# A change to a kernel

A Trainium2 kernel in raw Bass. Each change is traced through the code before it is run; then its result is given, and at the end why.

## The inputs

From the reference program:

~~~python
kernel_name = 'mk_xattn_ffn_d4_seqx_r8_530e8c'
~~~

The reference program's inputs, by name, type and shape:

~~~text
x: float32 [4, 256, 256]
itok_BxS_13_99985: int32 [4, 256]
ctx_2048: float32 [4, 256, 256]
L0_ffn_w1: float32 [682, 256]
L0_ffn_w3: float32 [682, 256]
L0_ffn_w2: float32 [256, 682]
L1_xattn_w: float32 [256]
L1_xattn_u: float32 [256]
L1_ffn_gate_weight: float32 [64, 256]
L1_ffn_inv_mapping: int32 [8, 8]
L1_ffn_mask_up_W: float32 [8, 256, 8]
L1_ffn_gate_W: float32 [8, 176, 256]
L1_ffn_gate_qa: float32 [8, 8, 8, 256]
L1_ffn_gate_qb: float32 [8, 8, 176, 8]
L1_ffn_gate_scale: float32 [8, 176]
L1_ffn_up_W: float32 [8, 176, 256]
L1_ffn_up_qa: float32 [8, 8, 8, 256]
L1_ffn_up_qb: float32 [8, 8, 176, 8]
L1_ffn_up_scale: float32 [8, 176]
L1_ffn_down_W: float32 [8, 256, 176]
L1_ffn_down_qa: float32 [8, 8, 8, 176]
L1_ffn_down_qb: float32 [8, 8, 256, 8]
L1_ffn_down_scale: float32 [8, 256]
L1_ffn_sh_gate_W: float32 [352, 256]
L1_ffn_sh_up_W: float32 [352, 256]
L1_ffn_sh_down_W: float32 [256, 352]
L2_xattn_Wq: float32 [256, 256]
L2_xattn_bq: float32 [256]
L2_xattn_Wkv: float32 [256, 512]
L2_xattn_bkv: float32 [512]
L2_xattn_Wp: float32 [256, 256]
L2_xattn_bp: float32 [256]
L2_ffn_w1: float32 [704, 256]
L2_ffn_w2: float32 [704, 256]
L2_ffn_w3: float32 [256, 704]
L3_xattn_Wq: float32 [256, 256]
L3_xattn_Wg: float32 [256, 256]
L3_xattn_bg: float32 [256]
L3_xattn_Wkv: float32 [512, 256]
L3_xattn_Wo: float32 [256, 256]
L3_ffn_gate_w: float32 [1024, 256]
L3_ffn_up_w: float32 [1024, 256]
L3_ffn_down_w: float32 [256, 1024]
~~~

## The kernel

This version passes the check below. Parts that the changes do not touch are left out, as marked.

~~~python
from contextlib import ExitStack
import math
import concourse.bass as bass
from concourse import mybir
ALU = mybir.AluOpType
ACT = mybir.ActivationFunctionType
AX = mybir.AxisListType
F32 = mybir.dt.float32
BF16 = mybir.dt.bfloat16
I32 = mybir.dt.int32
I16 = mybir.dt.int16
F16 = mybir.dt.float16
F32R = mybir.dt.float32r
P = 128
D = 256
KC = D // P
BATCH = 4
SEQ = 256
TOK = BATCH * SEQ
TT = TOK // P
HALF = 512
TH = TOK // HALF
TOKENS_PER_EXPERT = 12500 // 4
NF = 8
NK = 8
NR = 8
NE = NF * NK
# ... lines 28 to 31 left out
GATES = NE + NF
# ... lines 33 to 44 left out
def build(nc, a, out, stop=None):
# ... lines 46 to 49 left out
    with ExitStack() as ctx:
        def sb(name, shape, dt=F32):
            return ctx.enter_context(nc.sbuf_tensor(name, shape, dt))
        def sem(name):
            return ctx.enter_context(nc.semaphore(name))
        ps = ctx.enter_context(nc.psum_tensor("ps", [P, 8, 512], F32))
        x_t = sb("x_t", [P, KC, TOK])
        xn_t = sb("xn_t", [P, KC, TOK])
        xc = sb("xc", [P, TH, KC, HALF])
        sq = sb("sq", [P, KC, HALF])
# ... lines 60 to 63 left out
        act_buf = sb("act_buf", [P, 2, HALF])
        hid_buf = sb("hid_buf", [P, 2, HALF])
# ... lines 66 to 71 left out
        with nc.sbuf_tensor("arena", [P, ARENA * 256], F32) as arena:
            pass
        split_names = []
        def over_arena(words, at):
            name = f"arena_split{len(split_names)}"
            split_names.append(name)
            with ExitStack() as place:
                if at:
                    place.enter_context(nc.sbuf_tensor(name + "_before", [P, at], F32))
                return place.enter_context(nc.sbuf_tensor(name, [P, words], F32R))
        class Cut:
            def __init__(self, kb):
                self.at = int(kb * 256)
            def __call__(self, shape, dt=F32, parts=P):
                n = 1
                for s in shape:
                    n *= s
                words = n if dt in (F32, I32, F32R) else (n + 1) // 2
                if dt == F32R:
                    self.at = -(-self.at // 8) * 8
                    words = -(-words // 8) * 8
                    v = over_arena(words, self.at)[0:parts, 0:n]
                else:
                    v = arena[0:parts, self.at:self.at + words]
                self.at += words
                assert self.at <= ARENA * 256, self.at / 256
                if dt not in (F32, F32R):
                    v = v.bitcast(dt)
                if len(shape) > 1:
                    names = "abcd"[:len(shape)]
                    v = v.rearrange(f"p ({' '.join(names)}) -> p {' '.join(names)}",
                                    **{c: s for c, s in zip(names[1:], shape[1:])})
                return v
# ... lines 105 to 107 left out
        tid = c([TOK], I32)
# ... lines 109 to 116 left out
        c = Cut(0)
        xn_parts = {"l0": [c([KC, TOK], F32R) for _ in range(2)]}
        hid_parts = {"l0": c([3, 2, HALF], F32R)}
        assert c.at / 256 <= 34
        c = Cut(ARENA - 24 - 18)
# ... lines 122 to 126 left out
        c = Cut(75.5)
        w_l1 = [c([3, D]), c([3, D]), c([KC, H1])]
        wt_l1 = [c([KC, H1]), c([KC, H1]), c([3, D])]
        gw_nat = c([D])
# ... lines 131 to 147 stand in the diff
        assert c.at / 256 <= late_at
        c = Cut(45.0625)
        slots = []
        for _ in range(2):
            slots.append(dict(
# ... lines 153 to 161 left out
        tern_tmp2 = Cut(45.0625)([6 * D])
        c = Cut(0)
        wk = dict(w=c([KC]), u=c([KC]), **{n: c([KC, 2, SEQ + 1]) for n in ("o", "p", "q")},
# ... lines 165 to 175 stand in the diff
        moe.update(xe_parts=c([TH, 2, KC, HALF], F32R))
        part_weights(slots[0])
        assert c.at / 256 <= 45.25
        c = Cut(0)
# ... lines 180 to 182 left out
        q_s = c([HEADS, TOK], BF16)
        k_s = c([HEADS, TOK], BF16)
# ... lines 185 to 187 left out
        v_t = xc[:, :, :, :].rearrange("p h k t -> p (h k t)").rearrange("p (k t) -> p k t", k=KC)
        vn_t = sq[:, :, :].rearrange("p k t -> p (k t)").bitcast(BF16).rearrange("p (k t) -> p k t", k=KC)
# ... lines 190 to 227 left out
        c = Cut(0)
# ... lines 229 to 231 left out
        xq_t = c([KC, TOK])
        h_tok = c([2, H3])
        h_act = c([H3])
# ... lines 235 to 243 stand in the diff
        x_ready = sem("x_ready")
        ln_mean, ln_xc, ln_sq, ln_var, ln_sd, ln_diag, ln_rows, xn_ready = (sem(n) for n in (
            "ln_mean", "ln_xc", "ln_sq", "ln_var", "ln_sd", "ln_diag", "ln_rows", "xn_ready"))
        hid_ready, act_ready, gated, hid_used, y_ready = (sem(n) for n in (
            "hid_ready", "act_ready", "gated", "hid_used", "y_ready"))
        xn_high, xn_low, hid_high, hid_low = (sem(n) for n in ("xn_high", "xn_low", "hid_high", "hid_low"))
        tern_part, tern_sum = sem("tern_part"), sem("tern_sum")
        mx_step = sem("mx_step")
        exp_in, exp_out = sem("exp_in"), sem("exp_out")
        wk_d, wk_g, wk_decay, wk_in, wk_mix, wk_den, wk_inv = (sem(n) for n in (
# ... lines 254 to 265 stand in the diff
        vn_ready, vn_turned, v_copied = sem("vn_ready"), sem("vn_turned"), sem("v_copied")
        att_s, att_max, att_bias, att_exp, att_v, att_o_used, att_pe_turned, att_pe_copied = (
            sem(n) for n in ("att_s", "att_max", "att_bias", "att_exp", "att_v", "att_o_used", "att_pe_turned",
                             "att_pe_copied"))
        att_t = [sem(f"att_t{i}") for i in range(7)]
        att_rz = sem("att_rz")
        ot_turned, ot_copied, att_done = sem("ot_turned"), sem("ot_copied"), sem("att_done")
        lx_kv, lx_min_r, lx_exp_r, lx_kf, lx_v, lx_sum, lx_bd = (sem(n) for n in (
            "lx_kv", "lx_min_r", "lx_exp_r", "lx_kf", "lx_v", "lx_sum", "lx_bd"))
        lx_qg, lx_qmin_r, lx_act, lx_qf, lx_att, lx_or, lx_x = (sem(n) for n in (
            "lx_qg", "lx_qmin_r", "lx_act", "lx_qf", "lx_att", "lx_or", "lx_x"))
        xt_turned, xt_copied, xq_ready, xq_turned, xq_copied = (sem(n) for n in (
            "xt_turned", "xt_copied", "xq_ready", "xq_turned", "xq_copied"))
        res_copied = sem("res_copied")
        m_gu, m_act, m_mul, m_h, m_ht, m_htc, m_o, m_res = (sem(n) for n in (
            "m_gu", "m_act", "m_mul", "m_h", "m_ht", "m_htc", "m_o", "m_res"))
        stored = [sem("stored_even"), sem("stored_odd")]
# ... lines 283 to 347 left out
        def part_of(name, part):
            g0, g1 = marks[name]
# ... lines 350 to 387 left out
        l0 = std_ffn("l0", wt_l0, H0)
        l1 = std_ffn("l1", wt_l1, H1)
        l2 = std_ffn("l2", wt_l2, H2)
        unit = split_unit = 0
# ... lines 392 to 425 left out
        def tok(h):
            return slice(h * HALF, (h + 1) * HALF)
# ... lines 428 to 445 left out
        def _(sp):
            sp.dma_start(x_nat, a["x"].rearrange("b (c p) d -> p (b c) d", p=P)).then_inc(load["x"], 16)
            sp.dma_start(ctx_nat, a["ctx_2048"].rearrange("b (c p) d -> p (b c) d", p=P)).then_inc(load["ctx"], 16)
            sp.dma_start(tid, a["itok_BxS_13_99985"].rearrange("b s -> (b s)").partition_broadcast(P)
                         ).then_inc(load["tid"], 16)
            def rows_in(dst, src, s):
                full = src.shape[0] // P
                sp.dma_start(dst[:, 0:full, :], src[0:full * P, :].rearrange("(c p) d -> p c d", p=P)).then_inc(s, 16)
                if src.shape[0] % P:
                    sp.dma_start(dst[0:src.shape[0] % P, full, :], src[full * P:, :]).then_inc(s, 16)
            for w, n in zip(w_l0, ("L0_ffn_w1", "L0_ffn_w3", "L0_ffn_w2")):
                rows_in(w, a[n], load["l0"])
            for w, n in zip(w_l1, ("L1_ffn_sh_gate_W", "L1_ffn_sh_up_W", "L1_ffn_sh_down_W")):
                rows_in(w, a[n], load["l1"])
            sp.dma_start(gw_nat[0:NE, :], a["L1_ffn_gate_weight"]).then_inc(load["mu"], 16)
            for k in range(KC):
                sp.dma_start(mu_nat[:, k], a["L1_ffn_mask_up_W"][:, k * P:(k + 1) * P, :].rearrange("f p k -> p f k")
                             ).then_inc(load["mu"], 16)
            sp.dma_start(inv_row[0:NE], a["L1_ffn_inv_mapping"].rearrange("f k -> (f k)").partition_broadcast(NE)
                         ).then_inc(load["inv"], 16)
            for w, n in zip(w_l2, ("L2_ffn_w1", "L2_ffn_w2", "L2_ffn_w3")):
                rows_in(w, a[n], load["l2"])
            for w, n in zip(w_l3, ("L3_ffn_gate_w", "L3_ffn_up_w", "L3_ffn_down_w")):
                rows_in(w, a[n], load["l3"])
# ... lines 470 to 476 stand in the diff
                        ("L1_ffn_gate_W", "L1_ffn_gate_qb", "L1_ffn_gate_qa", "L1_ffn_gate_scale"),
                        ("L1_ffn_up_W", "L1_ffn_up_qb", "L1_ffn_up_qa", "L1_ffn_up_scale"))):
                    r0 = 64 * j
                    go(b["main"][:, j, :], a[w][f1, 0:P].rearrange("f p d -> p (f d)"))
                    go(b["rest"][r0:r0 + REST], a[w][f1, P:INNER].rearrange("f p d -> p (f d)"))
                    go(b["qa"][r0:r0 + 64], a[qa][f1].rearrange("f k r d -> (f k r) d"))
                    go(b["qb"][:, r0:r0 + 64].rearrange("p (k r) -> p k r", k=NK),
                       a[qb][f1, :, 0:P, :].rearrange("f k p r -> p (f k) r"))
                    go(b["qb_rest"][r0:r0 + REST, r0:r0 + 64].rearrange("p (k r) -> p k r", k=NK),
                       a[qb][f1, :, P:INNER, :].rearrange("f k p r -> p (f k) r"))
                    go(b["s_main"][:, j:j + 1], a[sc][f1, 0:P].rearrange("f p -> p f"), True)
                    go(b["s_rest"][r0:r0 + REST], a[sc][f1, P:INNER].rearrange("f p -> p f"), True)
                down = a["L1_ffn_down_W"][f1].rearrange("f (c p) d -> p (f c) d", p=P)
                go(b["d"][:, :, PACK:], down[:, :, 0:P])
                go(b["d"][:, :, 64:PACK], down[:, :, P:INNER])
                dqa = a["L1_ffn_down_qa"][f1].rearrange("f k r d -> (f k r) d")
                go(b["dqa"][0:64, PACK:], dqa[:, 0:P])
                go(b["dqa"][0:64, 64:PACK], dqa[:, P:INNER])
                for i in range(KC):
                    go(b["d"][:, i, 0:64].rearrange("p (k r) -> p k r", k=NK),
                       a["L1_ffn_down_qb"][f1, :, i * P:(i + 1) * P, :].rearrange("f k p r -> p (f k) r"))
                go(b["s_down"], a["L1_ffn_down_scale"][f1].rearrange("f (c p) -> p (f c)", p=P), True)
            sp.wait_ge(x_ready, 2 * LN["wkv"] + 2)
# ... lines 500 to 519 stand in the diff
                             allow_slow_non_contiguous=True).then_inc(load["l2x"], 16)
            sp.dma_start(att_small["bpp"], a["L2_xattn_bp"].rearrange("(k p) -> p k", p=P),
                             allow_slow_non_contiguous=True).then_inc(load["l2x"], 16)
            for u in range(UNITS):
                if by_pe(u):
                    continue
                sp.wait_ge(att_exp, u + 1)
                if u >= 8:
                    sp.wait_ge(att_v, u - 7)
                sp.dma_start_transpose(att_yt[:, u % 8].bitcast(BF16), att_y[:, u % 4, :].bitcast(BF16)
                                       ).then_inc(att_t[u % 8], 16)
            sp.wait_ge(x_ready, 2 * LN["l2"] + 2)
# ... lines 532 to 536 left out
            for t in range(TT):
                sp.wait_ge(m_res, t + 1)
                sp.dma_start(rows[t], res[:, t % 2, :]).then_inc(stored[t % 2], 16)
            for s in stored:
                sp.wait_ge(s, 16 * TT // 2)
        @block.gpsimd
        def _(pool):
            made = 0
            def step(ins):
                nonlocal made
                made += 1
                ins.then_inc(pool_step, 1)
                pool.wait_ge(pool_step, made)
# ... lines 550 to 552 left out
            step(pool.affine_select(out=ident[:, :], in_=ones[:, :], compare_op=ALU.is_equal, fill=0.0, base=0,
                                    pattern=[[-1, P]], channel_multiplier=1))
            step(pool.tensor_copy(ident_b[:, :], ident[:, :]))
            pool.sem_inc(const_ready, 1)
            hm = head_mask[:, :].rearrange("p (a b) -> p a b", a=P // HD)
            on = ones[:, :].rearrange("p (a b) -> p a b", a=P // HD)
            step(pool.affine_select(out=hm, in_=on, compare_op=ALU.is_ge, fill=0.0, base=0,
# ... lines 560 to 585 stand in the diff
                step(pool.memset(b["rest"], 0.0))
                step(pool.memset(b["qb_rest"], 0.0))
                step(pool.memset(b["dqa"], 0.0))
                step(pool.memset(b["s_rest"], 0.0))
            pool.sem_inc(slots_clear, 1)
        @block.tensor
        def _(pe):
            def mm(o, l, r, start, stop):
                return pe.matmul(o, l, r, start=start, stop=stop)
            def ln_mean_of(name, h):
# ... lines 596 to 598 left out
                if name == "l2x":
                    pe.wait_ge(moe_x, 2 * NF + h)
# ... lines 601 to 674 left out
            def ternary(n):
# ... lines 676 to 678 left out
                mm(ps[:, 7, 0:6], ones[:, :], tern_s[n - 1][:, 0:6], True, True).then_inc(tern_sum, 1)
# ... lines 680 to 703 left out
            def turn_first(f, s):
                b = slots[s]
                pe.wait_ge(moe_fixed, f + 1)
# ... lines 707 to 709 left out
                turned(P, 1, 256, b["dqa"][0:64, PACK:]).then_inc(moe_turn_a, 1)
# ... lines 711 to 713 left out
                last.then_inc(moe_turn_d, 1)
            def turn_second(f, s):
# ... lines 716 to 719 left out
                turned(P, 1, 384, b["qb_rest"][0:PACK]).then_inc(moe_turn_a, 1)
# ... lines 721 to 724 left out
                last.then_inc(moe_turn_d, 1)
# ... lines 726 to 732 left out
            def logits():
                pe.wait_ge(xn_ready, 2 * LN["l1"] + 2)
# ... lines 735 to 760 left out
            ffn(l1, norm_and_router)
            turn_first(0, 0)
            pe.wait_ge(rt_gt, 1)
            for t in range(TT):
                last = pe.transpose(ps[0:GATES, 6 + t // 4, (t % 4) * P:(t % 4 + 1) * P], rt["gt"][:, t, :], ident[:, :])
            last.then_inc(rt_gatest, 1)
            pe.wait_ge(moe_ev_act, 1)
            pe.wait_ge(moe_ev_dve, 1)
            turn_second(0, 0)
            pe.wait_ge(moe_ev_act, 2)
            pe.wait_ge(moe_ev_dve, 2)
# ... lines 772 to 795 stand in the diff
                    for i, j in ((0, 0), (0, 1), (1, 0)):
                        last = mm(o, w[:, i, k * m:(k + 1) * m], moe["xe_parts"][:, h, j, k, :],
                                  start and k == 0 and i == j, stop and k == KC - 1 and i == 1)
                return last
            def codes(f, s, h):
                n = f * 2 + h
                if h == 0:
                    pe.wait_ge(moe_ev_act, f * 2 + 1)
                    pe.wait_ge(moe_ev_dve, f * 2 + 1)
                pe.wait_ge(moe_xl, n + 1)
                in_parts(ps[:, 0, :], slots[s]["qaT"], h, True, True).then_inc(moe_a, 1)
            def inner(f, s, h, last_expert):
                n = f * 2 + h
                b, aw = slots[s], moe["aw"]
                if h == 0:
                    pe.wait_ge(moe_ev_act, f * 2 + 2)
                if h == 0:
                    pe.wait_ge(moe_ev_dve, f * 2 + 2)
                elif not last_expert:
                    pe.wait_ge(moe_ev_dve, f * 2 + 3)
# ... lines 816 to 818 left out
                pe.wait_ge(moe_aw, n + 1)
                mm(ps[:, 2, :], b["qbT"][0:64, :], aw[0:64, :], False, True).then_inc(moe_h, 1)
                mm(ps[:, 3, :], b["qbT"][64:128, :], aw[64:128, :], False, True).then_inc(moe_h, 1)
                mm(ps[0:PACK, 4, :], b["qb_restT"], aw, False, True).then_inc(moe_h, 1)
            def down_codes(f, s, h):
                n = f * 2 + h
                pe.wait_ge(moe_hg, n * 2 + 2)
                mm(ps[0:64, 2, :], slots[s]["dqaT"], moe["h"], True, False)
                mm(ps[0:64, 2, :], slots[s]["dqa_restT"][64:PACK, :], moe["pack"][64:PACK, :], False, True
                   ).then_inc(moe_ad, 1)
            def result_first(f, s, h):
                n = f * 2 + h
                pe.wait_ge(moe_x, n + 1)
                for o in range(KC):
                    mm(ps[:, 5 + o, :], slots[s]["dT"][:, o * P:(o + 1) * P], moe["h"], True, False)
            def result_second(f, s, h):
                n = f * 2 + h
                pe.wait_ge(moe_awd, n + 1)
                for o in range(KC):
                    last = mm(ps[:, 5 + o, :], slots[s]["packT"][0:PACK, o * P:(o + 1) * P], moe["pack"][0:PACK, :],
                              False, True)
                last.then_inc(moe_y, 1)
            def unit(f, s, h, final):
                ahead = (f, s, 1) if h == 0 else (f + 1, 1 - s, 0)
                inner(f, s, h, final)
# ... lines 844 to 850 stand in the diff
                if not final:
                    pe.wait_ge(moe_xe, f * 2 + (h + 2))
                    (turn_first, turn_second)[h](f + 1, 1 - s)
                result_first(f, s, h)
                if not final or h == 0:
                    codes(*ahead)
                else:
                    ln_var_of("l2x", 0)
# ... lines 859 to 869 stand in the diff
            pe.wait_ge(load["l2w"], 16 * 4)
            pe.wait_ge(xn_ready, 2 * LN["l2x"] + 1)
            for n in range(2 * TT):
# ... lines 873 to 887 left out
                mm(o, ones[0:1, :], row, False, True).then_inc(pj_ready, 1)
# ... lines 889 to 1030 left out
            def tokens_turned_back(src, h, done=None):
                for k in range(KC):
                    if done is not None:
                        pe.wait_ge(*done(2 * h + k))
# ... lines 1035 to 1097 left out
        def _(act):
            def ln_sq_of(name, h):
# ... lines 1100 to 1103 left out
                act.activation(ln_sq_tile(name, h), xc[:, h], ACT.Square).then_inc(ln_sq, 1)
# ... lines 1105 to 1109 left out
            def ln_high(name, h):
                if name in SPLIT:
                    act.wait_ge(xn_ready, 2 * LN[name] + h + 1)
                    act.activation(xn_parts[name][0][:, :, tok(h)], xn_t[:, :, tok(h)], ACT.Copy).then_inc(xn_high, 1)
# ... lines 1114 to 1203 left out
            ffn(l1, ACT.Silu, None, norm_and_router)
            def copy_first(f, s):
                b = slots[s]
                act.wait_ge(moe_turn_a, f * 2 + 1)
                act.activation(b["qaT"][:, 0, :], ps[:, 1, 0:256], ACT.Copy)
                act.activation(b["dqa_restT"][0:PACK], ps[0:PACK, 1, 320:384], ACT.Copy)
                act.activation(b["dqaT"], ps[:, 1, 256:320], ACT.Copy).then_inc(moe_ev_act, 1)
            def copy_second(f, s):
                b = slots[s]
                act.wait_ge(moe_turn_a, f * 2 + 2)
                act.activation(b["restT"][:, 0, :], ps[:, 1, 0:KC * PACK], ACT.Copy)
                act.activation(b["qbT"], ps[:, 1, 256:384], ACT.Copy)
                act.activation(b["qb_restT"], ps[:, 1, 384:384 + PACK], ACT.Copy).then_inc(moe_ev_act, 1)
            copy_first(0, 0)
# ... lines 1218 to 1232 stand in the diff
            def unit(f, s, h, final):
                n = f * 2 + h
                act.wait_ge(moe_h, n * 3 + 1)
                act.activation(moe["s"][:, 0, :], ps[:, 2, :], ACT.Silu).then_inc(moe_s, 1)
                act.wait_ge(moe_h, n * 3 + 3)
# ... lines 1238 to 1257 stand in the diff
                t = n % TT
                if n == 1:
                    ln_sq_of("l2x", 1)
# ... lines 1261 to 1263 left out
                if n < TT:
                    act.activation(k_tok[:, t, :], ps[:, n % 4, 0:D], ACT.Copy).then_inc(pj_used, 1)
                else:
                    act.activation(q_tok[:, t, :], ps[:, n % 4, 0:D], ACT.Copy, scale=1.0 / math.sqrt(HD)
# ... lines 1268 to 1328 left out
            for n in range(4, 8):
                h, k = divmod(n - 4, 2)
                act.wait_ge(xt_turned, n + 1)
                act.activation(x_tok[:, 4 * h:4 * h + 4, k * P:(k + 1) * P],
                               ps[:, n - 4, :].rearrange("p (t d) -> p t d", t=4), ACT.Copy).then_inc(res_copied, 1)
            for n in range(4):
                h, k = divmod(n, 2)
                act.wait_ge(xq_turned, n + 1)
                act.activation(xq_t[:, k, tok(h)], ps[:, 4 + k, :], ACT.Copy).then_inc(xq_copied, 1)
# ... lines 1338 to 1342 left out
            def hidden_copied(t):
# ... lines 1344 to 1346 left out
                act.activation(hq_t[:, t % 2].rearrange("p a b -> p (a b)").rearrange("p (a b) -> p a b", a=2), ps[:, 4:6, :],
                               ACT.Copy).then_inc(m_htc, 1)
# ... lines 1349 to 1354 left out
        def _(dve):
            made = 0
            def step(ins):
                nonlocal made
                made += 1
                ins.then_inc(dve_step, 1)
                dve.wait_ge(dve_step, made)
            TS, TTN, STT = dve.tensor_scalar, dve.tensor_tensor, dve.scalar_tensor_tensor
# ... lines 1363 to 1369 left out
            def ln_diag_of(name, h):
# ... lines 1371 to 1375 left out
                TTN(rsd_diag[:, :, :], ident[:, :].unsqueeze(1).to_broadcast([P, 4, P]),
                    rsd[:, h, :].unsqueeze(2).to_broadcast([P, 4, P]), ALU.mult).then_inc(ln_diag, 1)
# ... lines 1378 to 1387 left out
            def ln_low(name, h):
                if name in SPLIT:
                    dve.wait_ge(xn_high, 2 * SPLIT[name] + h + 1)
                    high, low = xn_parts[name]
                    TTN(low[:, :, tok(h)], xn_t[:, :, tok(h)], high[:, :, tok(h)], ALU.subtract).then_inc(xn_low, 1)
# ... lines 1393 to 1398 left out
            def ffn(s, gate, y_scale=None, between=None, lead=None):
                at = ln_steps(s["n"])
                for h in range(TH):
# ... lines 1402 to 1404 left out
                    for i in range(s["n"]):
# ... lines 1406 to 1412 left out
                        gate(h, i, r, act_buf[0:r, u % 2, :], ps[0:r, 2 * (u % 2), :], ps[0:r, 2 * (u % 2) + 1, :],
                             hid_buf[0:r, u % 2, :]).then_inc(gated, 1)
# ... lines 1415 to 1489 left out
            dve.wait_ge(load["tid"], 16)
# ... lines 1491 to 1504 left out
            def maxima(n):
# ... lines 1506 to 1512 left out
                STT(W["e1"], o0, w, kk, ALU.add, ALU.subtract).then_inc(wk_d, 1)
                STT(W["e3"], kk, u, o0, ALU.add, ALU.subtract).then_inc(wk_g, 1)
# ... lines 1515 to 1534 left out
            def quotient(h):
# ... lines 1536 to 1540 left out
                TTN(x_t[:, :, tok(h)], x_t[:, :, tok(h)], W["e3"], ALU.subtract).then_inc(x_ready, 1)
            dve.wait_ge(load["wku"], 32)
# ... lines 1543 to 1566 left out
            def fold_scales(f, s, round_):
                b = slots[s]
                dve.wait_ge(load[f"moe{s}"], round_ * SLOT_LOADED + SLOT_LOADED)
# ... lines 1570 to 1575 left out
                TTN(v, v, b["s_down"].unsqueeze(2).to_broadcast([P, KC, 64]), ALU.mult).then_inc(moe_fixed, 1)
            def copy_first(f, s):
                b = slots[s]
                dve.wait_ge(moe_turn_d, f * 2 + 1)
                dve.tensor_copy(b["mainT"][:, 0, :], ps[:, 3, :]).then_inc(moe_high, 1)
                dve.wait_ge(moe_high, f + 1)
                TTN(b["mainT"][:, 1, :], ps[:, 3, :], b["mainT"][:, 0, :], ALU.subtract)
                dve.wait_ge(moe_ev_act, f * 2 + 1)
                TTN(b["qaT"][:, 1, :], ps[:, 1, 0:256], b["qaT"][:, 0, :], ALU.subtract).then_inc(moe_ev_dve, 1)
            def copy_second(f, s):
                b = slots[s]
                dve.wait_ge(moe_turn_d, f * 2 + 2)
                dve.tensor_copy(b["dT"], ps[:, 3, 0:256])
                dve.tensor_copy(b["packT"][0:PACK], ps[0:PACK, 3, 256:512])
                dve.wait_ge(moe_ev_act, f * 2 + 2)
                TTN(b["restT"][:, 1, :], ps[:, 1, 0:KC * PACK], b["restT"][:, 0, :], ALU.subtract
                    ).then_inc(moe_ev_dve, 1)
            ln_xc_of("l1", 1)
# ... lines 1594 to 1604 stand in the diff
            step(TS(iv[:, 1, :], iv[:, 0, :], 0.0, float(NE), ALU.is_lt, ALU.mult))
            step(TTN(iv[:, 0, :], iv[:, 0, :], iv[:, 1, :], ALU.add))
            step(TS(iv[:, 2, :], iv[:, 0, :], 0.0, float(NE - 1), ALU.max, ALU.min))
            dve.wait_ge(const_ready, 1)
            step(TS(esel[0:NE, :], iv[:, 2, :], e_col[0:NE, :], None, ALU.is_equal))
# ... lines 1610 to 1612 left out
            def norm_and_router(i):
                if i == 0:
                    ln_diag_of("l1", 1)
                if i == 1:
                    ln_xn_of("l1", 1)
# ... lines 1618 to 1623 left out
            def top_experts(h):
# ... lines 1625 to 1636 left out
                STT(R["wd"], R["mr"][:, :, 0:NE], -2.0, R["sc"][:, :, 0:NE], ALU.is_equal, ALU.mult).then_inc(rt_wd, 1)
            ffn(l1, gate_std, None, norm_and_router, top_experts)
            dve.wait_ge(rt_flat, 1)
            fl, fm = (R[n].rearrange("p t (f k) -> p (t f) k", k=NK) for n in ("fl", "fm"))
            step(dve.tensor_copy(R["fl"], ps[:, 6, :].rearrange("p (t e) -> p t e", e=NE)))
            step(dve.tensor_reduce(R["gt"][:, :, NE:GATES], R["fl"].rearrange("p t (f k) -> p t f k", k=NK), AX.X, ALU.add))
            step(TS(R["fm"], R["fl"], 0.0, -1e9, ALU.is_equal, ALU.mult))
            step(TTN(R["fm"], R["fm"], R["fl"], ALU.add))
            step(dve.tensor_reduce(R["gmx"], fm, AX.X, ALU.max))
            step(TTN(fm, fm, b3(R["gmx"], NK), ALU.subtract))
# ... lines 1647 to 1649 left out
            step(dve.tensor_reduce(R["gmx"], fm, AX.X, ALU.add))
            step(dve.reciprocal(R["gmx"], R["gmx"]))
            TTN(R["gt"][:, :, 0:NE].rearrange("p t (f k) -> p t f k", k=NK),
# ... lines 1653 to 1664 stand in the diff
                    dve.wait_ge(moe_xl, f * 2 + h)
                TTN(moe["xe"], ps[:, 0:2, :], xn_t[:, :, tok(h)], ALU.add).then_inc(moe_xe, 1)
            def x_low(f, s, h):
                dve.wait_ge(moe_xh, f * 2 + (h + 1))
                parts = moe["xe_parts"]
                TTN(parts[:, h, 1], moe["xe"], parts[:, h, 0], ALU.subtract).then_inc(moe_xl, 1)
# ... lines 1671 to 1678 stand in the diff
                    at += 1
                    ins.then_inc(mx_step, 1)
                    dve.wait_ge(mx_step, unit * 9 + at)
                at = 0
                v = w_l3_all[:, bass.ds(unit * 2, 2), :].rearrange("p a b -> p (a b)").rearrange(
                    "p (a b) -> p a b", b=MX_BLOCK)
# ... lines 1685 to 1692 stand in the diff
                dve.wait_ge(moe_s, n * 2 + 1)
                TTN(M["h"], M["h"], M["s"][:, 0, :], ALU.mult).then_inc(moe_hg, 1)
                v = M["pack"][64:PACK, :]
                dve.wait_ge(moe_h, n * 3 + 3)
                TTN(v, ps[64:PACK, 4, :], M["sr"][64:PACK, h, :], ALU.mult).then_inc(moe_sm, 1)
                dve.wait_ge(moe_sm, n * 2 + 2)
                dve.wait_ge(moe_s, n * 2 + 2)
                TTN(v, v, M["s"][64:PACK, 1, :], ALU.mult).then_inc(moe_hg, 1)
                ahead = (f, s, 1) if h == 0 else (f + 1, 1 - s, 0)
                if not final or h == 0:
                    corrected(*ahead)
                else:
                    ln_xc_of("l2x", 0)
                dve.wait_ge(moe_ad, n + 1)
                TTN(M["pack"][0:64, :], ps[0:64, 2, :], M["wr"][0:64, h, :], ALU.mult).then_inc(moe_awd, 1)
                if not final or h == 0:
                    x_low(*ahead)
                if not final:
# ... lines 1711 to 1718 stand in the diff
                    ln_diag_of("l2x", 0)
                dve.wait_ge(moe_y, n + 1)
                TTN(x_t[:, :, tok(h)], ps[:, 5:7, :], x_t[:, :, tok(h)], ALU.add).then_inc(moe_x, 1)
                if h == 1 and round_ is not None:
# ... lines 1723 to 1739 stand in the diff
                for h in range(TH):
                    unit(f, f % 2, h, f == NF - 1, None)
                    for i in TERN2[(f - NF + 2) * TH + h]:
                        tern2(i)
            dve.sem_inc(weights_fixed, 1)
            ln_xn_of("l2x", 0)
            A = att_small
# ... lines 1747 to 1753 left out
            def split_heads(is_q, h):
# ... lines 1755 to 1757 left out
                amax, inv = A["amax"][:, half], A["inv"][:, half]
# ... lines 1759 to 1792 left out
            TS(vn_t, v_t, ROUND, None, ALU.subtract).then_inc(vn_ready, 1)
# ... lines 1794 to 1825 left out
            for n in range(4):
                h, k = divmod(n, 2)
                dve.wait_ge(ot_turned, n + 1)
                TS(o_t[:, k, tok(h)], ps[:, n, :], A["sv"][:, k:k + 1], None, ALU.mult).then_inc(ot_copied, 1)
# ... lines 1830 to 1847 left out
            for t in range(TT):
# ... lines 1849 to 1854 left out
                TS(lx_min[:, t % 2, :], ps[:, t % 2, 0:D], 0.0, None, ALU.min).then_inc(lx_min_r, 1)
# ... lines 1856 to 1956 left out
~~~

## The check

Each version is built for the chip and then run in the instruction-level simulator with its race detector on. The run must end, and the outputs must be finite and agree with the reference within bounds. A version can fail by a data race, a semaphore race, a deadlock, NaN or inf, wrong values, a read of memory that it has not written, or a refusal by the build. The simulator fills memory that was never written with NaN and refuses most reads of bytes that still belong to an earlier tile. The race detector takes semaphore waits and drains, with what follows from them, as order. Queue order serves between TensorE's matmuls and transposes, except in the row-tile case below; on another engine it does not order a compute instruction's write after an earlier compute instruction's read, whatever the distance. It also counts as data races, when nothing orders them, two engines on one PSUM bank and 32-partition quadrant, reads included; two matmuls from different row tiles of one tiling mode into one bank and quadrant; and two Pool instructions in which different Q7 cores both read or both write the same 16 partitions, the cores being counted from each operand's start partition. A wait on an engine's compute instruction covers its earlier compute instructions. Most reads of SBUF or PSUM bytes last written under another tensor's name are refused, padding included.

## Change 1, to the kernel above

~~~diff
--- before.py
+++ after.py
@@ -131,17 +131,12 @@
         gw_t = c([KC, NE])
         mu_nat = c([KC, NF, NK])
         mu_t = c([D])
-        rep = c([P])
-        sc_rep = c([P])
-        group_mask = c([NF])
         inv_row = c([NE], I32)
         inv_f = c([3, NE])
         e_col = c([1])
         esel = c([NE])
-        gate_parts = c([2, TOK], F32R)
         mu_parts = c([2, D], F32R)
-        rep_r = c([P], F32R)
-        sc_rep_r = c([P], F32R)
+        mu_s = c([NF, D], F32R)
         mx_pow = c([2 * D])
         mx_sc = c([2, 2 * D // MX_BLOCK])
         tern_s.append(c([32]))
@@ -165,11 +160,16 @@
                   **{n: c([TH, KC, 2, SEQ]) for n in ("e1", "e2", "e3", "e4")})
         assert c.at / 256 <= 45.0625
         c = Cut(0)
-        masked = Cut(0)([2, 2, TOK], F32R)
+        gates = [dict(wr=c([TH, HALF]), sr=c([TH, HALF])), dict(wr=act_buf[:, :, :], sr=hid_buf[:, :, :])]
+        for b in gates:
+            b["w"] = c([TOK], F32R)
+        gate_full = sq[:, :, :].rearrange("p k t -> p (k t)")
+        gate_high, gate_low = (t[:, :, :].bitcast(F32R) for t in (act_buf, hid_buf))
+        c = Cut(0)
         rt = dict(mx=c([TT]), sum=c([TT]), e=c([TT, NE]), sc=c([TT, NE + 2]), top=c([TT, 8]),
                   mr=c([TT, NE + 2]), wd=c([TT, NE]), wdT=c([TOK]), fl=c([TT, NE]), fm=c([TT, NE]),
                   gmx=c([TT * NF]), gt=c([TT, GATES]))
-        moe = dict(xe=xc[:, 0], s=xc[:, 1], h=sq[:, 0, :], pack=sq[:, 1, :], wr=act_buf[:, :, :], sr=hid_buf[:, :, :],
+        moe = dict(xe=xc[:, 0], s=xc[:, 1], h=sq[:, 0, :], pack=sq[:, 1, :],
                    aw=c([HALF]))
         c.at = -(-c.at // 8) * 8
         sq_after_moe = arena[:, c.at:c.at + KC * HALF].rearrange("p (k t) -> p k t", k=KC)
@@ -235,9 +235,13 @@
         hq_t = c([2, 8, P])
         x_tok = c([TT, D])
         res = c([2, D])
+        gate_dram = nc.dram_tensor("gate_dram", (NF, TOK), F32, kind="Internal").ap()
+        spread_dram = nc.dram_tensor("spread_dram", (NE * NR, TOK), F32, kind="Internal").ap()
+        part_dram = nc.dram_tensor("part_dram", (2, NE, TOK), F32R, kind="Internal").ap()
+        mu_dram = nc.dram_tensor("mu_dram", (2, NE, D), F32R, kind="Internal").ap()
         dve_step, act_step, pool_step = sem("dve_step"), sem("act_step"), sem("pool_step")
         const_ready = sem("const_ready")
-        load = {n: sem("load_" + n) for n in ("ctx", "x", "tid", "l0", "l1", "mu", "wku", "inv", "moe0", "moe1",
+        load = {n: sem("load_" + n) for n in ("ctx", "x", "tid", "l0", "l1", "mu", "wku", "inv", "moe0", "moe1", "gates0", "gates1", "mu_s",
                                                "l2w", "l2x", "l2", "l3x", "bg", "l3")}
         turned, evac_act, evac_dve = sem("turned"), sem("evac_act"), sem("evac_dve")
         weights_fixed = sem("weights_fixed")
@@ -254,12 +258,14 @@
             "wk_d", "wk_g", "wk_decay", "wk_in", "wk_mix", "wk_den", "wk_inv"))
         rt_logits, rt_wd, rt_wdt, rt_wdt_sb, rt_flat, rt_gt, rt_gatest, rt_gates_sb = (sem(n) for n in (
             "rt_logits", "rt_wd", "rt_wdt", "rt_wdt_sb", "rt_flat", "rt_gt", "rt_gatest", "rt_gates_sb"))
-        moe_masked, moe_fixed, moe_turn_a, moe_turn_d, moe_ev_act, moe_ev_dve, slots_clear = (sem(n) for n in (
-            "moe_masked", "moe_fixed", "moe_turn_a", "moe_turn_d", "moe_ev_act", "moe_ev_dve", "slots_clear"))
+        mu_split, mu_out, gate_parted, gate_out, gate_spread = (sem(n) for n in (
+            "mu_split", "mu_out", "gate_parted", "gate_out", "gate_spread"))
+        moe_fixed, moe_turn_a, moe_turn_d, moe_ev_act, moe_ev_dve, slots_clear = (sem(n) for n in (
+            "moe_fixed", "moe_turn_a", "moe_turn_d", "moe_ev_act", "moe_ev_dve", "slots_clear"))
         moe_xh, moe_xl, moe_high = sem("moe_xh"), sem("moe_xl"), sem("moe_high")
-        (moe_mu, moe_wrm, moe_srm, moe_xe, moe_wr, moe_sr, moe_a, moe_aw, moe_h, moe_s, moe_sm, moe_hg, moe_ad,
+        (moe_mu, moe_xe, moe_a, moe_aw, moe_h, moe_s, moe_sm, moe_hg, moe_ad,
          moe_awd, moe_y, moe_x) = (sem(n) for n in (
-             "moe_mu", "moe_wrm", "moe_srm", "moe_xe", "moe_wr", "moe_sr", "moe_a", "moe_aw", "moe_h", "moe_s",
+             "moe_mu", "moe_xe", "moe_a", "moe_aw", "moe_h", "moe_s",
              "moe_sm", "moe_hg", "moe_ad", "moe_awd", "moe_y", "moe_x"))
         pj_ready, pj_used, v_ready, qk_split, head_turned, head_copied = (sem(n) for n in (
             "pj_ready", "pj_used", "v_ready", "qk_split", "head_turned", "head_copied"))
@@ -470,7 +476,7 @@
             def load_slot(f, s):
                 b = slots[s]
                 done = load[f"moe{s}"]
-                f1 = bass.ds(f, 1)
+                f1 = slice(f, f + 1)
                 def go(dst, src, columns=False):
                     sp.dma_start(dst, src, allow_slow_non_contiguous=columns).then_inc(done, 16)
                 for j, (w, qb, qa, sc) in enumerate((
@@ -500,20 +506,55 @@
             for n, d in (("L1_xattn_w", wk["w"]), ("L1_xattn_u", wk["u"])):
                 sp.dma_start(d, a[n].rearrange("(k p) -> p k", p=P),
                              allow_slow_non_contiguous=True).then_inc(load["wku"], 16)
+            def load_gates(f, s):
+                b, done = gates[s], load[f"gates{s}"]
+                for i, j in enumerate((0, 1, 0)):
+                    sp.dma_start(b["w"][NK * i:NK * (i + 1), :], part_dram[j, NK * f:NK * (f + 1), :]).then_inc(done, 16)
+                wr, sr = (b[n].rearrange("p h t -> p (h t)") for n in ("wr", "sr"))
+                for i in range(2):
+                    sp.dma_start(wr[64 * i:64 * (i + 1), :], spread_dram[64 * f:64 * (f + 1), :]).then_inc(done, 16)
+                sp.dma_start(sr, gate_dram[f, :].partition_broadcast(P)).then_inc(done, 16)
             sp.wait_ge(slots_clear, 1)
             load_slot(0, 0)
             load_slot(1, 1)
+            sp.wait_ge(mu_split, 1)
+            for j in range(2):
+                sp.dma_start(mu_dram[j], mu_parts[0:NE, j, :]).then_inc(mu_out, 16)
+            sp.wait_ge(mu_out, 32)
+            for i, j in enumerate((0, 1, 0)):
+                sp.dma_start(mu_s[NK * i:NK * (i + 1)],
+                             mu_dram[(0, 0, 1)[i]].rearrange("(f k) d -> k f d", k=NK)).then_inc(load["mu_s"], 16)
+            def spread(f0, f1):
+                sp.dma_start(spread_dram[64 * f0:64 * f1, :].rearrange("(m r) t -> m r t", r=NR),
+                             gate_full[NK * f0:NK * f1, :].unsqueeze(1).to_broadcast([NK * (f1 - f0), NR, TOK])
+                             ).then_inc(gate_spread, 16)
+            sp.wait_ge(rt_gates_sb, 1)
+            spread(0, 1)
+            sp.dma_start(gate_dram, gate_full[NE:GATES, :]).then_inc(gate_out, 16)
+            for j, v in enumerate((gate_high, gate_low)):
+                sp.wait_ge(gate_parted, j + 1)
+                sp.dma_start(part_dram[j], v[0:NE].rearrange("p h t -> p (h t)")).then_inc(gate_out, 16)
+            spread(1, NF)
+            sp.wait_ge(gate_out, 48)
+            sp.wait_ge(gate_spread, 16)
+            load_gates(0, 0)
+            sp.wait_ge(gate_spread, 32)
+            load_gates(1, 1)
             sp.wait_ge(x_ready, 2 * LN["l1"] + 4)
             bkv = a["L2_xattn_bkv"]
             for d, w in ((wkv2, a["L2_xattn_Wkv"]), (wq2, a["L2_xattn_Wq"])):
                 sp.dma_start(d, w.rearrange("(k p) n -> p k n", p=P)).then_inc(load["l2w"], 16)
             sp.dma_start(bq_row, a["L2_xattn_bq"].unsqueeze(0)).then_inc(load["l2w"], 16)
             sp.dma_start(bk_row, bkv[0:D].unsqueeze(0)).then_inc(load["l2w"], 16)
-            with sp.Fori(1, NF // 2) as pair:
-                for s in range(2):
-                    sp.wait_ge(moe_turn_a, pair * 4 + (2 * s - 2))
-                    sp.wait_ge(moe_turn_d, pair * 4 + (2 * s - 2))
-                    load_slot(pair * 2 + s, s)
+            for f in range(2, NF):
+                s = f % 2
+                sp.wait_ge(moe_turn_a, 2 * f - 2)
+                sp.wait_ge(moe_turn_d, 2 * f - 2)
+                load_slot(f, s)
+                sp.wait_ge(moe_mu, 2 * f - 2)
+                sp.wait_ge(moe_awd, 2 * f - 2)
+                sp.wait_ge(moe_sm, 4 * f - 4)
+                load_gates(f, s)
             sp.wait_ge(moe_x, 2 * NF + 1)
             sp.dma_start(wp2, a["L2_xattn_Wp"].rearrange("(k p) n -> p k n", p=P)).then_inc(load["l2x"], 16)
             sp.dma_start(att_small["bvp"], bkv[D:2 * D].rearrange("(k p) -> p k", p=P),
@@ -560,26 +601,8 @@
                                     pattern=[[-HD, P // HD], [0, HD]], channel_multiplier=1))
             step(pool.affine_select(out=hm, in_=hm, compare_op=ALU.is_ge, fill=0.0, base=HD - 1,
                                     pattern=[[HD, P // HD], [0, HD]], channel_multiplier=-1))
-            g0 = group_mask[0:NE, :]
-            step(pool.memset(group_mask, 1.0))
-            step(pool.affine_select(out=g0, in_=g0, compare_op=ALU.is_ge, fill=0.0, base=0,
-                                    pattern=[[-NK, NF]], channel_multiplier=1))
-            step(pool.affine_select(out=g0, in_=g0, compare_op=ALU.is_ge, fill=0.0, base=NK - 1,
-                                    pattern=[[NK, NF]], channel_multiplier=-1))
-            g1 = group_mask[NE:GATES, :]
-            step(pool.affine_select(out=g1, in_=g1, compare_op=ALU.is_equal, fill=0.0, base=0,
-                                    pattern=[[-1, NF]], channel_multiplier=1))
-            step(pool.memset(sc_rep[0:NE, :], 0.0))
-            step(pool.memset(sc_rep[NE:GATES, :], 1.0))
-            step(pool.memset(rep[0:NE, :], 0.0))
-            step(pool.memset(rep[NE:GATES, :], 0.0))
-            rp = rep[0:NE, :].rearrange("p (a k r) -> p a k r", a=2, k=NK)
-            for m in range(NF):
-                step(pool.affine_select(out=rp, in_=rp, compare_op=ALU.not_equal, fill=1.0, base=-NK * m,
-                                        pattern=[[0, 2], [-1, NK], [0, NR]], channel_multiplier=1))
             step(pool.iota(e_col[0:NE, :], pattern=[[0, 1]], base=0, channel_multiplier=1,
                            allow_small_or_imprecise_dtypes=True))
-            step(pool.memset(mu_t[NE:GATES, :], 0.0))
             pool.sem_inc(const_ready, 1)
             pool.wait_ge(x_ready, 2 * LN["wkv"] + 2)
             for b in slots:
@@ -772,24 +795,15 @@
             pe.wait_ge(rt_gates_sb, 1)
             pe.wait_ge(x_ready, 2 * LN["l1"] + 4)
             def correction(f, s, h):
-                n = f * 2 + h
-                g = [masked[0:GATES, s, j, tok(h)] for j in range(2)]
+                if f == 0 and h == 0:
+                    pe.wait_ge(load["mu_s"], 16 * 3)
                 if h == 0:
-                    pe.wait_ge(moe_masked, f + 1)
+                    pe.wait_ge(load[f"gates{s}"], 16 * 6 * (f // 2 + 1))
                     pe.wait_ge(moe_ev_act, f * 2 + 1)
-                if not (isinstance(f, int) and n == 0):
-                    pe.wait_ge(moe_sr, n)
-                mm(ps[:, 7, :], rep_r[0:GATES, :], g[0], True, False)
-                mm(ps[:, 7, :], rep_r[0:GATES, :], g[1], False, True).then_inc(moe_wrm, 1)
                 for o in range(KC):
-                    high, low = (mu_parts[0:GATES, j, o * P:(o + 1) * P] for j in range(2))
-                    mm(ps[:, o, :], high, g[0], True, False)
-                    mm(ps[:, o, :], high, g[1], False, False)
-                    last = mm(ps[:, o, :], low, g[0], False, True)
+                    last = mm(ps[:, o, :], mu_s[0:3 * NK, f, o * P:(o + 1) * P], gates[s]["w"][0:3 * NK, tok(h)],
+                              True, True)
                 last.then_inc(moe_mu, 1)
-                pe.wait_ge(moe_wr, n + 1)
-                mm(ps[:, 7, :], sc_rep_r[0:GATES, :], g[0], True, False)
-                mm(ps[:, 7, :], sc_rep_r[0:GATES, :], g[1], False, True).then_inc(moe_srm, 1)
             def in_parts(o, w, h, start, stop):
                 m = w.shape[2] // KC
                 for k in range(KC):
@@ -844,7 +858,6 @@
                 if not final or h == 0:
                     correction(*ahead)
                 else:
-                    pe.wait_ge(moe_sr, 2 * NF)
                     ternary(2)
                     ln_mean_of("l2x", 0)
                 down_codes(f, s, h)
@@ -859,11 +872,7 @@
                 result_second(f, s, h)
             correction(0, 0, 0)
             codes(0, 0, 0)
-            with pe.Fori(0, NF // 2 - 1) as pair:
-                for s in range(2):
-                    for h in range(TH):
-                        unit(pair * 2 + s, s, h, False)
-            for f in (NF - 2, NF - 1):
+            for f in range(NF):
                 for h in range(TH):
                     unit(f, f % 2, h, f == NF - 1)
             ln_rows_of("l2x", 0)
@@ -1218,15 +1227,10 @@
             act.wait_ge(exp_in, 2)
             act.activation(rt["fm"], rt["fm"], ACT.Exp).then_inc(exp_out, 1)
             act.wait_ge(rt_gatest, 1)
-            act.activation(gate_parts[0:GATES, 0, :].rearrange("p (a b) -> p a b", a=2), ps[0:GATES, 6:8, :],
+            act.activation(gate_full[0:GATES].rearrange("p (a b) -> p a b", a=2), ps[0:GATES, 6:8, :],
                            ACT.Copy).then_inc(rt_gates_sb, 1)
+            act.activation(gate_high[0:GATES], ps[0:GATES, 6:8, :], ACT.Copy).then_inc(gate_parted, 1)
             copy_second(0, 0)
-            def spread(f, s, h):
-                n = f * 2 + h
-                act.wait_ge(moe_wrm, n + 1)
-                act.activation(moe["wr"][:, h, :], ps[:, 7, :], ACT.Copy).then_inc(moe_wr, 1)
-                act.wait_ge(moe_srm, n + 1)
-                act.activation(moe["sr"][:, h, :], ps[:, 7, :], ACT.Copy).then_inc(moe_sr, 1)
             def x_high(f, s, h):
                 act.wait_ge(moe_xe, f * 2 + (h + 1))
                 act.activation(moe["xe_parts"][:, h, 0], moe["xe"], ACT.Copy).then_inc(moe_xh, 1)
@@ -1238,20 +1242,14 @@
                 act.activation(moe["s"][64:PACK, 1, :], ps[0:REST, 4, :], ACT.Silu).then_inc(moe_s, 1)
                 if not final or h == 0:
                     ahead = (f, s, 1) if h == 0 else (f + 1, 1 - s, 0)
-                    spread(*ahead)
                     x_high(*ahead)
                 if not final:
                     (copy_first, copy_second)[h](f + 1, 1 - s)
                 elif h:
                     ln_sq_of("l2x", 0)
                     ln_sd_of("l2x", 0)
-            spread(0, 0, 0)
             x_high(0, 0, 0)
-            with act.Fori(0, NF // 2 - 1) as pair:
-                for s in range(2):
-                    for h in range(TH):
-                        unit(pair * 2 + s, s, h, False)
-            for f in (NF - 2, NF - 1):
+            for f in range(NF):
                 for h in range(TH):
                     unit(f, f % 2, h, f == NF - 1)
             for n in range(2 * TT):
@@ -1594,11 +1592,9 @@
             fold_scales(0, 0, 0)
             dve.wait_ge(*copied(marks["small"][1] - 1))
             dve.wait_ge(const_ready, 2)
-            g = slice(0, GATES)
-            dve.tensor_copy(rep_r[g], rep[g])
-            dve.tensor_copy(sc_rep_r[g], sc_rep[g])
+            g = slice(0, NE)
             step(dve.tensor_copy(mu_parts[g, 0], mu_t[g]))
-            step(TTN(mu_parts[g, 1], mu_t[g], mu_parts[g, 0], ALU.subtract))
+            TTN(mu_parts[g, 1], mu_t[g], mu_parts[g, 0], ALU.subtract).then_inc(mu_split, 1)
             dve.wait_ge(load["inv"], 16)
             iv = inv_f[0:NE]
             step(dve.tensor_copy(iv[:, 0, :], inv_row[0:NE]))
@@ -1653,12 +1649,8 @@
                 R["fm"].rearrange("p t (f k) -> p t f k", k=NK),
                 R["gmx"].rearrange("p (t f) -> p t f", f=NF).unsqueeze(3).to_broadcast([P, TT, NF, NK]),
                 ALU.mult).then_inc(rt_gt, 1)
-            dve.wait_ge(rt_gates_sb, 1)
-            step(TTN(gate_parts[0:GATES, 1, :].rearrange("p (a b) -> p a b", a=2), ps[0:GATES, 6:8, :],
-                     gate_parts[0:GATES, 0, :].rearrange("p (a b) -> p a b", a=2), ALU.subtract))
-            def mask_gates(f, s):
-                TS(masked[0:GATES, s], gate_parts[0:GATES], group_mask[0:GATES, bass.ds(f, 1)], None, ALU.mult
-                   ).then_inc(moe_masked, 1)
+            dve.wait_ge(gate_parted, 1)
+            TTN(gate_low[0:GATES], ps[0:GATES, 6:8, :], gate_high[0:GATES], ALU.subtract).then_inc(gate_parted, 1)
             def corrected(f, s, h):
                 dve.wait_ge(moe_mu, f * 2 + (h + 1))
                 if not (isinstance(f, int) and f * 2 + h == 0):
@@ -1671,8 +1663,9 @@
             def weighted_codes(f, s, h):
                 n = f * 2 + h
                 dve.wait_ge(moe_a, n + 1)
-                dve.wait_ge(moe_wr, n + 1)
-                TTN(moe["aw"], ps[:, 0, :], moe["wr"][:, h, :], ALU.mult).then_inc(moe_aw, 1)
+                if h == 0:
+                    dve.wait_ge(load[f"gates{s}"], 16 * 6 * (f // 2 + 1))
+                TTN(moe["aw"], ps[:, 0, :], gates[s]["wr"][:, h, :], ALU.mult).then_inc(moe_aw, 1)
             def mx_weights(unit):
                 def after(ins):
                     nonlocal at
@@ -1685,8 +1678,7 @@
                 after(mx_quant(v, mx_pow, mx_sc[:, 0, :], mx_sc[:, 1, :], 16, after))
             def unit(f, s, h, final, round_):
                 n = f * 2 + h
-                M = moe
-                dve.wait_ge(moe_sr, n + 1)
+                M = dict(moe, wr=gates[s]["wr"], sr=gates[s]["sr"])
                 dve.wait_ge(moe_h, n * 3 + 2)
                 TTN(M["h"], ps[:, 3, :], M["sr"][:, h, :], ALU.mult).then_inc(moe_sm, 1)
                 dve.wait_ge(moe_sm, n * 2 + 1)
@@ -1711,8 +1703,6 @@
                     (copy_first, copy_second)[h](f + 1, 1 - s)
                 if not final or h == 0:
                     weighted_codes(*ahead)
-                if not final and h == 0:
-                    mask_gates(f + 1, 1 - s)
                 if round_ is not None:
                     mx_weights(n)
                 if final and h:
@@ -1723,17 +1713,16 @@
                     fold_scales(f + 2, s, round_)
             dve.wait_ge(x_ready, 2 * LN["l1"] + 4)
             dve.sem_inc(moe_x, 1)
-            mask_gates(0, 0)
             copy_second(0, 0)
             dve.wait_ge(load["l3"], 16 * 3)
             fold_scales(1, 1, 0)
             corrected(0, 0, 0)
             x_low(0, 0, 0)
             weighted_codes(0, 0, 0)
-            with dve.Fori(0, NF // 2 - 1) as pair:
-                for s in range(2):
-                    for h in range(TH):
-                        unit(pair * 2 + s, s, h, False, pair + 1)
+            dve.wait_ge(gate_spread, 32)
+            for f in range(NF - 2):
+                for h in range(TH):
+                    unit(f, f % 2, h, False, f // 2 + 1)
             tern2 = ternary(w_l2, H2, tern_s[1], tern_tmp2, (load["l2"], 16 * 5), 2)
             TERN2 = {0: (0, 1), 1: (2,), 2: (3, 4), 3: ()}
             for f in (NF - 2, NF - 1):
~~~

### Trace

1. Hunks in order.
- Late arena: drops `rep`, `sc_rep`, `group_mask`, `gate_parts`, `rep_r` and `sc_rep_r`, and adds `mu_s` [NF, D].
- Arena 0: `masked` becomes `gates`. Set 0 holds wr and sr in the arena, set 1 in `act_buf` and `hid_buf`, and each set has a `w`. `gate_full` lies on `sq`, `gate_high` and `gate_low` on `act_buf` and `hid_buf`.
- Four internal DRAM tensors; semaphores swapped.
- SP: DRAM staging, `spread`, `load_gates`, unrolled slot loop.
- Pool: masks removed.
- PE: `correction` is one matmul per output bank (banks 0 and 1); bank 7 is dropped; `moe_sr` waits removed; loop unrolled.
- ACT: writes `gate_full` and `gate_high`, loses `spread`.
- DVE: `mu_split`, `gate_low`, no `mask_gates`, waits on load semaphores, a wait on `gate_spread` 32.

2. Space. Removed words are 128+128+8+2048+128+128 = 2568 and `mu_s` adds 2048, so the late region shrinks. Each gates set at Cut(0) takes its `w` of 1024 words, set 0 also 2048, in total 4096. `rt` spans 8+8+512+528+64+528+512+1024+512+512+64+576 = 4848 words, so `aw` and `xe_parts`, cut after `rt`, lie above the gates.

3. Does `load_gates(0, 0)` overwrite live `rt` data? The last reader is the transpose of `rt["gt"]`, counted by `rt_gatest`. ACT waits on that before `rt_gates_sb`, and SP waits on `rt_gates_sb`. DVE's reads of fm and gmx precede `rt_gt`, which PE awaits. Closed.

4. Are `sq`, `act_buf` and `hid_buf` free when the gates go in? ACT writes after `rt_gatest`. PE's reads of `hid_buf` precede its transposes, and DVE's gating reads of `act_buf` precede `rt_gt`. DVE writes `gate_low` after `gate_parted` 1, which follows the same chain. No open access here.

5. PSUM banks 6 and 7. ACT reads them twice, then increments `gate_parted`; DVE reads after `wait_ge(gate_parted, 1)`. PE's later writes come after `moe_ev_dve` 2, which DVE raises in `copy_second(0, 0)`, behind the `gate_low` read. The removed `moe_sr` wait before `ternary(2)` guarded ACT reads of bank 7 that no longer exist.

6. Banks 0 and 1 in `correction`. Bank 0 was last used by codes, read by DVE before `moe_aw` n+1, which `inner` awaits. Bank 1 is read by the copies. Correction (f+1, 0) waits `moe_ev_act` 2f+3, and `inner(f, s, 1)` waited `moe_ev_dve` 2f+3. For (f, 1), `inner(f, s, 0)` waited 2f+2 on both. The removed waits are not needed.

7. Values. `w` holds gate parts (high, low, high) and `mu_s` holds (high, high, low), giving hh, hl and lh as before. Row k of block f in `mu_s` is mu row 8f+k, matching `part_dram[j, 8f:8f+8]`. The wr rows are gate 8f+k repeated NR times, twice, which is what `rep` made. sr is group gate f on all 128 partitions, as `sc_rep` made. The K is 24 rows from partition 0. Types agree across each DMA (F32R to F32R, F32 to F32), so no cast is asked of the SP queue.

8. The mu path. DVE's step on part 0 and then `mu_split` cover both parts. Two DMAs raise `mu_out`, and the only wait is for 32, the full total. Three loads raise `mu_s` to 48, awaited in full. Group rows of `mu_t` are no longer read.

9. `load_gates` counts: 3 + 2 + 1 = 6 DMAs, 96 per round. f=2 waits `moe_mu` 2, `moe_awd` 2, `moe_sm` 4, the values after expert 0's second half; f=7 waits 12, 12, 24, after expert 5. Those cover `w`, wr (the DVE increment also covers `weighted_codes`) and sr. PE passed the previous 96 before `moe_mu`, so rounds do not mix. SP's wait for expert f-2 to end needs only gates f-2 and f-1, both already loaded, so there is no cycle.

10. `gate_out`: `gate_dram` gives 16, two `part_dram` stores 32, one wait for 48. All three must land. Sound.

11. `gate_spread`. SP issues `spread(0, 1)`, then `gate_dram`, waits `gate_parted` 1 and 2, and issues `spread(1, NF)`. Only then come `wait_ge(gate_out, 48)` and `wait_ge(gate_spread, 16)`. Is anything making the first spread complete before the second starts? `gate_parted` comes from ACT and DVE, neither of which waits on a spread, and `gate_out` counts other DMAs. So both spreads can be in flight, each adding 16 to one semaphore, total 32.

12. Does SP queue order close it? The Trainium skill, on DMA, says completion is not FIFO per issuing engine. It also says two DMAs in flight on one semaphore let a threshold be passed by the later one's engine completions before the earlier has landed. The first spread has outer dim 8 and 64 written rows; the second has outer dim 56. By rule k divides both slowest dims, so 8 engines each; the other 8 counts are written by the sequencer at once for each DMA. Then 8 + 8 early counts already make 16, with no data landed. The value 16 can thus be reached by different increments.

13. Consequence: `load_gates(0, 0)` reads `spread_dram[0:64]`, written by `spread(0, 1)`, and the wait for 16 does not by itself order that read. The mistake yields an ambiguous wait. The wait precedes the read. The later waits for 32, by SP before `load_gates(1, 1)` and by DVE before writing `moe["h"]` on `sq`, are totals and sound.

14. Remaining: `gate_dram` reading `sq` against DVE's writes closes through `gates0`, which DVE awaited and which was issued after `gate_out` 48. Semaphores: five `moe_` names go and eight come, too small a change to matter.

15. Weighing. Everything else traced closes. The single fault is `wait_ge(gate_spread, 16)` with two unordered 16-increments possible. It is present on every run for a detector that follows order, and is met at the wait, before the read of `spread_dram`. A semaphore race is expected; a report as a data race on `spread_dram` is the nearest alternative.

Verdict before the run: it fails with a semaphore race (chance of passing: 12 in 100).

### Result

The version was refused by the build.

~~~text
ValueError: only gpsimd can initiate dmas that cast (dtypes that differ, or float32r to float32r), but attempted to cast in_=AP(tensor=SBTensorHandle(name='arena_split6', shape=VecI64([128, 512]), dtype=dt.float32r, base_partition=0, manual_sbuf_range=None, manual_base_name=None, donated_from=None), offset=0, ap=[[512, 64], [1, 256]], const_val=None, runtime_checks=(), dep_tracking_offset=None) to out=AP(tensor=DRamTensorHandle(name='mu_dram', shape=VecI64([2, 64, 256]), dtype=dt.float32r, base_partition=0, manual_sbuf_range=None, manual_base_name=None, donated_from=None), offset=0, ap=[[256, 64], [1, 256]], const_val=None, runtime_checks=(), dep_tracking_offset=None)
  line 1943, in kernel: build(nc, args, out)
  line 451, in build: @block.sync
  line 522, in _: sp.dma_start(mu_dram[j], mu_parts[0:NE, j, :]).then_inc(mu_out, 16)
~~~

## Trying a fix

The message refuses `sp.dma_start(mu_dram[j], mu_parts[0:NE, j, :])`: 64 rows of 256 words, float32r on both sides. A float32r destination makes the DMA a cast, which only gpsimd may issue. The added line that declares `mu_dram` as F32R sets it off. The same slip stands in the loads of `mu_s`, the stores to `part_dram` and the loads of `w`. The repair has to store through F32 views on SP and let gpsimd do the rounding loads, so that matmul operands are still written as F32R. Gpsimd needs the store totals, `moe_mu` before reuse, and its own count for `w`. Separately, `gate_spread` 16 is ambiguous with both spreads in flight; the first must be awaited before the second is issued.

~~~diff
--- before.py
+++ after.py
@@ -238,9 +238,10 @@
         gate_dram = nc.dram_tensor("gate_dram", (NF, TOK), F32, kind="Internal").ap()
         spread_dram = nc.dram_tensor("spread_dram", (NE * NR, TOK), F32, kind="Internal").ap()
-        part_dram = nc.dram_tensor("part_dram", (2, NE, TOK), F32R, kind="Internal").ap()
-        mu_dram = nc.dram_tensor("mu_dram", (2, NE, D), F32R, kind="Internal").ap()
+        part_dram = nc.dram_tensor("part_dram", (2, NE, TOK), F32, kind="Internal").ap()
+        mu_dram = nc.dram_tensor("mu_dram", (2, NE, D), F32, kind="Internal").ap()
         dve_step, act_step, pool_step = sem("dve_step"), sem("act_step"), sem("pool_step")
         const_ready = sem("const_ready")
         load = {n: sem("load_" + n) for n in ("ctx", "x", "tid", "l0", "l1", "mu", "wku", "inv", "moe0", "moe1", "gates0", "gates1", "mu_s",
+                                               "gate_w0", "gate_w1",
                                                "l2w", "l2x", "l2", "l3x", "bg", "l3")}
         turned, evac_act, evac_dve = sem("turned"), sem("evac_act"), sem("evac_dve")
@@ -509,6 +510,4 @@
             def load_gates(f, s):
                 b, done = gates[s], load[f"gates{s}"]
-                for i, j in enumerate((0, 1, 0)):
-                    sp.dma_start(b["w"][NK * i:NK * (i + 1), :], part_dram[j, NK * f:NK * (f + 1), :]).then_inc(done, 16)
                 wr, sr = (b[n].rearrange("p h t -> p (h t)") for n in ("wr", "sr"))
                 for i in range(2):
@@ -520,9 +519,5 @@
             sp.wait_ge(mu_split, 1)
             for j in range(2):
-                sp.dma_start(mu_dram[j], mu_parts[0:NE, j, :]).then_inc(mu_out, 16)
-            sp.wait_ge(mu_out, 32)
-            for i, j in enumerate((0, 1, 0)):
-                sp.dma_start(mu_s[NK * i:NK * (i + 1)],
-                             mu_dram[(0, 0, 1)[i]].rearrange("(f k) d -> k f d", k=NK)).then_inc(load["mu_s"], 16)
+                sp.dma_start(mu_dram[j], mu_parts[0:NE, j, :].bitcast(F32)).then_inc(mu_out, 16)
             def spread(f0, f1):
                 sp.dma_start(spread_dram[64 * f0:64 * f1, :].rearrange("(m r) t -> m r t", r=NR),
@@ -532,10 +527,10 @@
             spread(0, 1)
             sp.dma_start(gate_dram, gate_full[NE:GATES, :]).then_inc(gate_out, 16)
-            for j, v in enumerate((gate_high, gate_low)):
+            for j, v in enumerate((act_buf, hid_buf)):
                 sp.wait_ge(gate_parted, j + 1)
-                sp.dma_start(part_dram[j], v[0:NE].rearrange("p h t -> p (h t)")).then_inc(gate_out, 16)
+                sp.dma_start(part_dram[j], v[0:NE, :, :].rearrange("p h t -> p (h t)")).then_inc(gate_out, 16)
+            sp.wait_ge(gate_spread, 16)
             spread(1, NF)
             sp.wait_ge(gate_out, 48)
-            sp.wait_ge(gate_spread, 16)
             load_gates(0, 0)
             sp.wait_ge(gate_spread, 32)
@@ -612,4 +607,15 @@
                 step(pool.memset(b["s_rest"], 0.0))
             pool.sem_inc(slots_clear, 1)
+            pool.wait_ge(mu_out, 32)
+            for i in range(3):
+                pool.dma_start(mu_s[NK * i:NK * (i + 1)],
+                               mu_dram[(0, 0, 1)[i]].rearrange("(f k) d -> k f d", k=NK)).then_inc(load["mu_s"], 16)
+            pool.wait_ge(gate_out, 48)
+            for f in range(NF):
+                if f >= 2:
+                    pool.wait_ge(moe_mu, 2 * f - 2)
+                for i, j in enumerate((0, 1, 0)):
+                    pool.dma_start(gates[f % 2]["w"][NK * i:NK * (i + 1), :],
+                                   part_dram[j, NK * f:NK * (f + 1), :]).then_inc(load[f"gate_w{f % 2}"], 16)
         @block.tensor
         def _(pe):
@@ -799,5 +805,5 @@
                     pe.wait_ge(load["mu_s"], 16 * 3)
                 if h == 0:
-                    pe.wait_ge(load[f"gates{s}"], 16 * 6 * (f // 2 + 1))
+                    pe.wait_ge(load[f"gate_w{s}"], 16 * 3 * (f // 2 + 1))
                     pe.wait_ge(moe_ev_act, f * 2 + 1)
                 for o in range(KC):
@@ -1665,5 +1671,5 @@
                 dve.wait_ge(moe_a, n + 1)
                 if h == 0:
-                    dve.wait_ge(load[f"gates{s}"], 16 * 6 * (f // 2 + 1))
+                    dve.wait_ge(load[f"gates{s}"], 16 * 3 * (f // 2 + 1))
                 TTN(moe["aw"], ps[:, 0, :], gates[s]["wr"][:, h, :], ALU.mult).then_inc(moe_aw, 1)
             def mx_weights(unit):
~~~

SP now moves F32 to F32 only, and gpsimd issues every DMA that ends in F32R. The parts are already rounded, so the second rounding should keep them. Each split count is 48 per round: PE passes `gate_w` before `moe_mu`, and DVE passes `gates` before `moe_awd`. The moved `gate_spread` wait leaves its 16 unambiguous. The change had never run past the build, so an overlap in the left-out arena lines is the main risk. Chance of passing: 60 in 100.

The patched version passed the check.

The run confirms that the patched version builds and passes the check; it was not run on a chip. The cast fault is cured. No run tested the `gate_spread` hunk alone, so that race is unproven, and the moved wait gives up the overlap of the two spreads. "The repair has to" was not shown: an F32 view of `mu_s` or `w` would be no cast on SP. "The first must be awaited before the second is issued" is too strong: a semaphore of its own for each spread would also make the 16 unambiguous.

## Why change 1 failed

The deciding rule is in the message, "dtypes that differ, or float32r to float32r", and in the Trainium skill's DMA page: a float32r source is read as float32, so a float32r destination always casts, and of the issuing queues only GpSimd's may cast.

Before the change, ACT and DVE wrote `gate_parts` and DVE wrote `mu_parts` with compute instructions. DVE made `masked` from `gate_parts`, and PE read `masked` and `mu_parts` in SBUF, so no DMA touched these float32r tiles.

On a chip. The build refuses this version, so no program exists and nothing reaches a chip.

The trace in hindsight. Step 7 went wrong: "Types agree across each DMA (F32R to F32R, F32 to F32), so no cast is asked of the SP queue". It assumed that equal dtypes mean no cast. A float32r destination under `sp.dma_start` was enough for the refusal.

Step 12 has a wrong number. With outer dim 56 the largest divisor up to 16 is 14, not 8. The early counts are then 8 + 2 = 10, so "8 + 8 early counts already make 16" is false. The concern survives in weaker form: six more engine completions, from either spread, would meet `wait_ge(gate_spread, 16)`. The second spread's increments are ordered neither after that wait nor after the increments it counts.

That second fault was never run. The patched version does not have it: it waits for `gate_spread` 16 before it issues `spread(1, NF)`. Step 15 called it "the single fault", which is false: the float32r destinations are another, and a build refusal comes before any run, so its verdict of a semaphore race was wrong too.

To carry over. To carry over to such a case: when a change adds DMAs on SP or ACT that touch float32r tiles or DRAM tensors, check the dtypes on both sides of each one: dtypes that differ, or float32r to float32r, count as a cast, which only GpSimd may issue, so equal dtypes on both sides are not enough where they are float32r.
